# A change to a kernel

A Trainium2 kernel in raw Bass. Each change is traced through the code before it is run; then its result is given, and at the end why.

## The inputs

From the reference program:

~~~python
kernel_name = 'mk_adj_resnorm_d4_adj_r2_ca4e2f'
~~~

The reference program's inputs, by name, type and shape:

~~~text
x: float32 [1354, 256]
adj: float32 [1354, 1354]
L0_gnn_weight: float32 [256, 256]
L1_gnn_W_sa: float32 [256, 256]
L1_gnn_a_sa: float32 [1, 512]
L1_gnn_W_gcnb: float32 [256, 256]
L1_gnn_b_gcnb: float32 [256]
L1_gnn_Wa: float32 [1, 512]
L1_gnn_ba: float32 [1]
L1_gnn_Wb: float32 [1, 512]
L1_gnn_bb: float32 [1]
L2_gnn_W: float32 [256, 256]
L2_gnn_b: float32 [256]
L3_gnn_W_stack: float32 [2, 256, 512]
~~~

## The kernel

This version passes the check below. Parts that the changes do not touch are left out, as marked.

~~~python
from contextlib import ExitStack
import concourse.bass as bass
from concourse import mybir
F32 = mybir.dt.float32
BF16 = mybir.dt.bfloat16
F32R = mybir.dt.float32r
ALU = mybir.AluOpType
ACT = mybir.ActivationFunctionType
AX = mybir.AxisListType
P = 128
BANK = 512
LN_EPS = 1e-5
ATTN_EPS = 1e-5
SLOPE = 0.01
MASKED = -3.0e38
class Count:
    def __init__(self, sem):
        self.sem = sem
class Own:
    def __init__(self, eng, sem):
        self.eng, self.sem, self.n = eng, sem, 0
    def mark(self, ins):
        self.n += 1
        ins.then_inc(self.sem, 1)
        return self.n
    def link(self, ins):
        self.eng.wait_ge(self.sem, self.mark(ins))
def gnn_stack(nc, x, adj, w0, w_sa, a_sa, w_gcn, b_gcn, wa, ba, wb, bb, w2, b2, w3, out):
    N, D = x.shape
    T = -(-N // P)
    FULL = N // P
    TAIL = N - FULL * P
    NP = T * P
    KD = D // P
    assert D == 2 * P and T - FULL == 1 and w3.shape[0] == 2
    CH = [(c, min(c + BANK, N)) for c in range(0, N, BANK)]
    NC = len(CH)
    EB = BANK // P
    BANKS_T = -(-T // EB)
    RING = 4
    MASKS = 6
    PARTS = 3
    XW = [6, 7, 3, 4, 5, 6]
    QB = [(0, 1), (2, 3), (5, 0), (0, 1), (0, 1), (2, 3)]
    SB = [0, 1, 4]
    G = 2 * NC
    LEAD_S = 4
    CROSS = 2 * EB
    WB = [5, 7, 5, 7, 5, 7, 5, 7, 5, 6, 5]
    XB = [5, 2, 3]
    FIN4 = {0: 0, 4: 1, 8: 2}
    FIN5 = {0: 3, 5: 4, 10: 5}
    def kk(k):
        return P if k < FULL else TAIL
    def grp(g):
        return g * EB, min(g * EB + EB, T)
    ctx = ExitStack()
    with ctx:
        ctx.enter_context(nc.allow_non_contiguous_dma(reason="weight vectors as columns"))
        def sb(name, shape, dt=F32):
            return ctx.enter_context(nc.sbuf_tensor(name, shape, dt))
        def sem(name):
            return Count(ctx.enter_context(nc.semaphore(name)))
        adjT = sb("adjT", [P, T, NP])
        x_all = sb("x_all", [P, T, D])
        xs = sb("xs", [P, 2, D])
        vbuf = sb("vbuf", [P, 4, D])
        ident = sb("ident", [P, P])
        identb = sb("identb", [P, P], BF16)
        ones = sb("ones", [P, P])
        GATE = -(-KD * (D + 2) * 4 // 32) * 32
        old = sb("old", [P, GATE // 4 + 3 * KD * D])
        old_base = nc.sbuf_base - GATE - 12 * KD * D
        def early(name, offset, shape):
            return nc.alloc_sbuf_tensor_at(name, shape, F32, offset=old_base + offset)
        Wg = early("Wg", 0, [P, KD, D + 2])
        Wsa = early("Wsa", GATE, [P, KD, D])
        ubc = early("ubc", GATE + 4 * KD * D, [P, 2, D])
        wabc = early("wabc", GATE + 8 * KD * D, [P, 2, D])
        rm = early("rm", 0, [P, 2, BANK])
        es = early("es", 8 * BANK, [P, 2, BANK])
        W2 = sb("W2", [P, KD, D])
        W2_base = nc.sbuf_base - KD * D * 4
        W3 = sb("W3", [P, 2, KD, 2 * D])
        W3_base = nc.sbuf_base - 16 * KD * D
        ucol = sb("ucol", [P, 2, KD])
        b1b = sb("b1b", [P, D])
        b2b = sb("b2b", [P, D])
        babb = sb("babb", [P, 2])
        nsl = sb("nsl", [P, T])
        nsr = sb("nsr", [P, T])
        xdot = sb("xdot", [P, T, 2])
        attraw = sb("attraw", [P, T, 2])
        att_t = sb("att_t", [P, T, 2])
        att = sb("att", [P, T, 2])
        dg = sb("dg", [P, 4, P])
        deg = sb("deg", [P, T])
        rowdeg = sb("rowdeg", [P, T])
        rdeg = sb("rdeg", [P, T])
        brow = sb("brow", [P, T])
        dent = sb("dent", [P, T])
        coef = sb("coef", [P, T])
        nhalf = sb("nhalf", [P, 1])
        stats = sb("stats", [P, 4, 6])
        mv = sb("mv", [P, 4, 2])
        veps = sb("veps", [P, 4, 1])
        rstd = sb("rstd", [P, 4, 1])
        rden = sb("rden", [P, G, EB])
        idle = sb("idle", [P, 1])
        negmax = sb("negmax", [P, EB])
        dots = sb("dots", [P, 2, D])
        dots_base = nc.sbuf_base - 8 * D
        LONG = NP * 4
        SLOT = T * D * 4
        FEAT = -(-T * 2 * (D + 2) * 4 // 32) * 32
        at_e, at_z = 0, FEAT
        at_h, at_x, at_p = at_z + SLOT, at_z + 2 * SLOT, at_z + 3 * SLOT
        at_n = at_p + SLOT
        at_s = at_n + LONG
        at_m = at_s + LONG
        at_g = at_m + 3 * LONG
        at_w = at_g + 2 * NP * 2
        END = at_w + 2 * KD * D * 4
        sb("arena", [P, END // 4])
        base = nc.sbuf_base - END
        def at(name, offset, shape, dt=F32):
            return nc.alloc_sbuf_tensor_at(name, shape, dt, offset=base + offset)
        adj_rows = at("adj_rows", 0, [P, 3, NP])
        hi = at("hi", 3 * LONG, [P, PARTS, T, P], F32R)
        lo = at("lo", 6 * LONG, [P, PARTS, T, P], F32R)
        xw = at("xw", 9 * LONG, [P, T, D], F32R)
        pos = at("pos", 11 * LONG, [P, T, D], BF16)
        posT = at("posT", 12 * LONG, [P, KD, NP], BF16)
        KB = 2 * KD * D
        w0n = at("w0n", 13 * LONG, [P, KD, D])
        w0s = at("w0s", 13 * LONG + 2 * KB, [P, KD, D], BF16)
        w0neg = at("w0neg", 13 * LONG + 3 * KB, [P, KD, D], BF16)
        w0T = at("w0T", 13 * LONG + 4 * KB, [P, KD, D], BF16)
        a_b = at("a_b", 14 * LONG, [P, 2 * D])
        Ub = at("Ub", 14 * LONG + 8 * D, [P, 2, KD, P])
        eb = at("eb", at_e, [P, RING, NP])
        xhl = at("xhl", at_e, [P, T, 2, D], F32R)
        zT = at("zT", at_z, [P, KD, NP])
        bias2 = at("bias2", at_z, [P, T, D])
        rows2 = at("rows2", at_h, [P, 2, NP])
        hT = at("hT", at_h, [P, KD, NP])
        cT = at("cT", at_h, [P, KD, NP])
        xb = at("xb", at_x, [P, T, D])
        xp5 = at("xp5", at_p, [P, T, D])
        nslb = at("nslb", at_n, [P, NP])
        esumb = at("esumb", at_s, [P, NP])
        mask_at = [at_m + b * LONG for b in range(3)] + [at_n, at_g, at_s]
        maskT = [at(f"maskT{b}", o, [P, NP], F32R) for b, o in enumerate(mask_at)]
        signs = at("signs", at_g, [P, 2, NP], BF16)
        M3 = at("M3", at_w, [P, 2, KD, D])
        W3T = at("W3T", at_e + 3 * LONG + 8 * D, [P, 2, KD, D])
        Wh = [at("Wh0", 0, [P, T, D]), at("Wh1", at_h, [P, T, D])]
        xT = [at("xT0", SLOT, [P, KD, NP]), at("xT1", at_z, [P, KD, NP])]
        QT = at("QT", at_x, [P, KD, NP])
        ST = [at("ST0", at_p, [P, T, BANK]), at("ST1", at_m, [P, T, BANK]), at("ST2", 0, [P, T, BANK])]
        rdb = nc.alloc_sbuf_tensor_at("rdb", [P, BANK], F32, offset=dots_base)
        dgd = nc.alloc_sbuf_tensor_at("dgd", [P, EB, P], F32, offset=W2_base)
        x1a = nc.alloc_sbuf_tensor_at("x1a", [P, CROSS, D], F32, offset=W3_base)
        x1b = at("x1b", at_w, [P, T - CROSS, D])
        psum = ctx.enter_context(nc.psum_tensor("psum", [P, 8, BANK], F32))
        def bank(b, lo_=0, hi_=BANK):
            return psum[:, b, lo_:hi_]
        def bankb(b):
            return psum[:, b, :].bitcast(BF16)
# ... lines 170 to 185 left out
            def __init__(s, n):
                s.var_ready, s.rstd_ready, s.x_ready = sem(n + "_var_ready"), sem(n + "_rstd_ready"), sem(n + "_x_ready")
        NA, NB, NM = Norm("binary"), Norm("attn"), Norm("mean")
# ... lines 189 to 204 left out
        C = Ready
# ... lines 206 to 214 left out
        NG = Norm("gat")
        block = ctx.enter_context(nc.Block())
        def chunk(g):
            c0, c1 = CH[g % NC]
            return c0, c1, c1 - c0
        def buf(g):
            return ST[2] if g == G - 1 else ST[g % 2]
        def sums_of(g):
            return vbuf[:, :, :].rearrange("p (k a) n -> p k (a n)", k=KD)[:, :, 0:chunk(g)[2]]
        def x1n(i):
            return x1a[:, i, :] if i < CROSS else x1b[:, i - CROSS, :]
        def tiles(g):
            c0, c1, _ = chunk(g)
            return range(c0 // P, -(-c1 // P))
        def tiles_to(g):
            return sum(len(tiles(n)) for n in range(g))
        @block.sync
        def _(sp):
            def load_rows(i):
                if i >= 3:
                    sp.wait_ge(adjT_turned.sem, (i - 2) * BANKS_T)
                sp.dma_start(adj_rows[:, i % 3, 0:N], adj[i * P:(i + 1) * P, :]).then_inc(adj_in[i % 3].sem, 16)
            load_rows(0)
            for g in range(BANKS_T):
                t0, t1 = grp(g)
                t1 = min(t1, FULL)
                sp.dma_start(x_all[:, t0:t1, :], x[t0 * P:t1 * P, :].rearrange("(t p) d -> p t d", p=P)).then_inc(x_in[g].sem, 16)
            sp.wait_ge(pads_zero.sem, 1)
# ... lines 243 to 270 left out
        def _(pool):
# ... lines 272 to 292 left out
            def rsqrt(nm, i):
                r = kk(i)
                pool.wait_ge(nm.var_ready.sem, i + 1)
                nc.gpsimd.tensor_tensor(rstd[0:r, i % 4, :], veps[0:r, i % 4, :], nhalf[0:r, :], ALU.pow)\
                    .then_inc(nm.rstd_ready.sem, 1)
# ... lines 298 to 312 left out
            def low_half(i):
                r = kk(i)
                pool.wait_ge(xh_ready.sem, i + 1)
                nc.gpsimd.tensor_tensor(xhl[0:r, i, 1, :], x_all[0:r, i, :], xhl[0:r, i, 0, :], ALU.subtract)\
                    .then_inc(xl_ready.sem, 1)
            def add_bias2(i):
                r = kk(i)
                pool.wait_ge(b2_scaled.sem, i + 1)
                nc.gpsimd.tensor_tensor(bias2[0:r, i, :], bias2[0:r, i, :], x_all[0:r, i, :], ALU.add).then_inc(xb2_ready.sem, 1)
# ... lines 322 to 342 left out
            for j in range(T):
                add_probs(4, j)
                if j - 2 in FIN4:
                    rsqrt(NG, FIN4[j - 2])
            for j in range(T):
                add_probs(5, j)
                if j in FIN5:
                    rsqrt(NG, FIN5[j])
            for i in range(len(FIN4) + len(FIN5), T):
                rsqrt(NG, i)
        @block.scalar
        def _(act):
            own = Own(act, act_own.sem)
            act.dma_start(w0n[:, :, :], w0.rearrange("(k p) d -> p k d", p=P)).then_inc(w0_in.sem, 16)
            def adj_evac(i):
                if i >= PARTS:
                    act.wait_ge(agga_done.sem, i - PARTS + 1)
                for g in range(BANKS_T):
                    k0, k1 = grp(g)
                    act.wait_ge(adjT_turned.sem, i * BANKS_T + g + 1)
                    src = bank((i % 2) * BANKS_T + g, 0, (k1 - k0) * P).rearrange("p (k n) -> p k n", n=P)
                    nc.scalar.activation(adjT[:, k0:k1, i * P:(i + 1) * P], src, ACT.Copy)
                    nc.scalar.activation(hi[:, i % PARTS, k0:k1, :], src, ACT.Copy).then_inc(adjT_banks_read.sem, 1)
# ... lines 366 to 379 left out
            def degree(n, rows, src, dst):
                act.wait_ge(act_own.sem, own.mark(nc.scalar.activation(signs[0:rows, n % 2, 0:N], src, ACT.Sign)))
                nc.scalar.activation(signs[0:rows, n % 2, 0:N], signs[0:rows, n % 2, 0:N], ACT.Square,
                                     accum_out=dst).then_inc(deg_ready.sem, 1)
            def col_degree(j):
                r = kk(j)
                degree(j, r, adjT[0:r, j, 0:N], deg[0:r, j:j + 1])
            def row_degree(i):
                r = kk(i)
                act.wait_ge(rows2_in[i % 2].sem, 16 * (i // 2 + (2 if r < P else 1)))
                degree(i, r, rows2[0:r, i % 2, 0:N], rowdeg[0:r, i:i + 1])
            def exp_scores(j):
                r = kk(j)
                act.wait_ge(score_ready.sem, j + 1)
                nc.scalar.activation(eb[0:r, j % RING, 0:N], eb[0:r, j % RING, 0:N], ACT.Exp).then_inc(exp_ready.sem, 1)
# ... lines 395 to 430 left out
            def w3T_evac(l):
                if l == 1:
                    act.wait_ge(m3_ps.sem, 1)
                for half in range(2):
                    act.wait_ge(w3_turned.sem, 2 * l + half + 1)
                    nc.scalar.activation(W3T[:, half, :, :], bank(half).rearrange("p (k n) -> p k n", k=KD),
                                         ACT.Copy).then_inc(w3T_ready.sem, 1)
            def m3_evac(l):
                act.wait_ge(m3_ps.sem, l + 1)
                nc.scalar.activation(M3[:, l, :, :], bank(2).rearrange("p (k n) -> p k n", k=KD),
                                     ACT.Copy).then_inc(m3_ready.sem, 1)
            def gate(i):
                r = kk(i)
                act.wait_ge(gate_in.sem, i + 1)
                nc.scalar.activation(vbuf[0:r, i % 4, :], vbuf[0:r, i % 4, :], ACT.Tanh, scale=0.5).then_inc(gate_ready.sem, 1)
            def high_half(i):
                r = kk(i)
                act.wait_ge(NB.x_ready.sem, i + 1)
                nc.scalar.activation(xhl[0:r, i, 0, :], x_all[0:r, i, :], ACT.Copy).then_inc(xh_ready.sem, 1)
            def scale_b2(i):
                r = kk(i)
                if i == 0:
                    act.wait_ge(rdeg_ready.sem, 1)
                    act.wait_ge(bias_in.sem, 16 * 6)
                nc.scalar.activation(bias2[0:r, i, :], b2b[0:r, :], ACT.Copy, scale=brow[0:r, i:i + 1]).then_inc(b2_scaled.sem, 1)
# ... lines 456 to 470 left out
            def xT_evac(i):
                r = kk(i)
                act.wait_ge(c_turned.sem, i + 1)
                nc.scalar.activation(xT[0][:, :, i * P:i * P + r], bank(2 + i % 2, 0, KD * P)
                                     .rearrange("p (k n) -> p k n", k=KD)[:, :, 0:r], ACT.Copy).then_inc(C.xT_ready.sem, 1)
            def wh_evac(i):
                r = kk(i)
                act.wait_ge(wh_done.sem, i + 1)
                nc.scalar.activation(Wh[0][0:r, i, :], psum[0:r, 5, 0:D], ACT.Copy).then_inc(C.proj_ready.sem, 1)
            def q_evac(g):
                c0, c1, w = chunk(g)
                for m in range(KD):
                    act.wait_ge(q_done.sem, g * KD + m + 1)
                    nc.scalar.activation(QT[:, m, c0:c1], bank(QB[g][m], 0, w), ACT.Copy).then_inc(qT_ready.sem, 1)
            def st_copy(g, j):
                r, w = kk(j), chunk(g)[2]
                n = g * T + j
                act.wait_ge(rm_step.sem, n + 1)
                if j == 0 and g >= 2:
                    act.wait_ge(sum_done.sem, min(g - 1, NC))
                if j == 0 and g == G - 1:
                    act.wait_ge(xT1_ready.sem, NC)
                nc.scalar.activation(buf(g)[0:r, j, 0:w], psum[0:r, SB[n % 3], 0:w], ACT.Copy).then_inc(st_ready.sem, 1)
            def max_diag(g):
                act.wait_ge(negmax_ready.sem, g + 1)
                if g >= 1:
                    act.wait_ge(max_ready.sem, g)
                for n, i in enumerate(tiles(g)):
                    r = kk(i)
                    nc.scalar.activation(dg[0:r, n, :], ident[0:r, :], ACT.Copy, scale=negmax[0:r, n:n + 1]).then_inc(dgm_ready.sem, 1)
            def exp_probs(g, j):
                r, w = kk(j), chunk(g)[2]
                act.wait_ge(sub_done.sem, g * T + j + 1)
                nc.scalar.activation(buf(g)[0:r, j, 0:w], buf(g)[0:r, j, 0:w], ACT.Exp).then_inc(prob_ready.sem, 1)
            def wh1_evac(i):
                r = kk(i)
                act.wait_ge(wh1_done.sem, i + 1)
                nc.scalar.activation(Wh[1][0:r, i, :], psum[0:r, WB[i], 0:D], ACT.Copy).then_inc(wh1_ready.sem, 1)
            def den_diag(g):
                act.wait_ge(rden_ready.sem, g + 1)
                if g >= 1:
                    act.wait_ge(rden_spread.sem, g)
                for n, i in enumerate(tiles(g)):
                    r = kk(i)
                    nc.scalar.activation(dgd[0:r, n, :], ident[0:r, :], ACT.Copy, scale=rden[0:r, g, n:n + 1]).then_inc(dgd_ready.sem, 1)
            def rdb_evac(g):
                w = chunk(g)[2]
                act.wait_ge(rden_spread.sem, g + 1)
                if g >= 1:
                    act.wait_ge(gat_read.sem, g)
                nc.scalar.activation(rdb[:, 0:w], bank(6, 0, w), ACT.Copy).then_inc(rdb_ready.sem, 1)
            def x1_copy(i):
                r = kk(i)
                act.wait_ge(x1_turned.sem, i + 1)
                if i == 0:
                    act.wait_ge(wh1_done.sem, T)
                    act.wait_ge(qT_ready.sem, KD * G)
                nc.scalar.activation(x1n(i)[0:r, :], psum[0:r, XB[i % 3], 0:D], ACT.Copy).then_inc(x1n_ready.sem, 1)
            for s in range(T + 1):
                if s < T:
                    xT_evac(s)
                if s >= 1:
                    wh_evac(s - 1)
                if s == 6:
                    q_evac(0)
                if s >= 7:
                    st_copy(0, s - 7)
            for j in range(T - 6, T):
                st_copy(0, j)
            q_evac(1)
            max_diag(0)
            q_evac(2)
            def both(g, s):
                st_copy(g + 1, s)
                if s + 2 < T:
                    exp_probs(g, s + 2)
            def turnover(g, last):
                exp_probs(g + 1, 0)
                exp_probs(g + 1, 1)
                den_diag(g)
                for s in range(last):
                    both(g + 1, s)
                    if s == 1:
                        rdb_evac(g)
            exp_probs(0, 0)
            exp_probs(0, 1)
            for s in range(T):
                both(0, s)
            max_diag(1)
            turnover(0, T)
            max_diag(2)
            q_evac(3)
            turnover(1, CROSS)
            exp_probs(2, T - 1)
            q_evac(4)
            den_diag(2)
            wh1_evac(0)
            wh1_evac(1)
            rdb_evac(2)
            for i in range(2, CROSS):
                wh1_evac(i)
            for j in range(CROSS, T):
                st_copy(3, j)
            q_evac(5)
            max_diag(3)
            wh1_evac(CROSS)
            wh1_evac(CROSS + 1)
            exp_probs(3, 0)
            exp_probs(3, 1)
            for s in range(T):
                both(3, s)
                if s == 0:
                    wh1_evac(T - 1)
                else:
                    x1_copy(s - 1)
            x1_copy(T - 1)
            max_diag(4)
            exp_probs(4, 0)
            exp_probs(4, 1)
            for s in range(T):
                both(4, s)
            max_diag(5)
            for j in range(T):
                exp_probs(5, j)
        @block.vector
        def _(dve):
            own = Own(dve, dve_own.sem)
            own.link(nc.vector.memset(x_all[:, FULL, :], 0.0))
            nc.vector.memset(adj_rows[:, :, N:NP], 0.0).then_inc(pads_zero.sem, 1)
            nc.vector.memset(rdeg[:, :], 0.0)
            nc.vector.memset(attraw[:, :, :], 0.0)
            nc.vector.memset(xdot[:, :, :], 0.0)
            own.link(nc.vector.memset(Ub[:, :, :, :], 0.0))
            dve.wait_ge(w0_in.sem, 16)
            own.link(nc.vector.tensor_scalar(w0neg[:, :, :], w0n[:, :, :], 0.0, None, ALU.is_lt))
            nc.vector.scalar_tensor_tensor(out=w0s[:, :, :], in0=w0n[:, :, :], scalar=0.0, in1=w0neg[:, :, :],
                                           op0=ALU.is_gt, op1=ALU.subtract).then_inc(w0_signed.sem, 1)
            def lower_bits(i, groups=range(BANKS_T)):
                for g in groups:
                    k0, k1 = grp(g)
                    dve.wait_ge(adjT_banks_read.sem, BANKS_T * i + g + 1)
                    last = nc.vector.tensor_tensor(lo[:, i % PARTS, k0:k1, :], adjT[:, k0:k1, i * P:(i + 1) * P], hi[:, i % PARTS, k0:k1, :],
                                                   ALU.subtract)
                    if g == BANKS_T - 1:
                        last.then_inc(lo_ready.sem, 1)
            def positive(g):
                t0, t1 = grp(g)
                dve.wait_ge(x_in[g].sem, 48 if g == BANKS_T - 1 else 16)
                nc.vector.tensor_scalar(pos[:, t0:t1, :], x_all[:, t0:t1, :], 0.0, None, ALU.is_gt).then_inc(pos_ready.sem, 1)
            positive(0)
            positive(1)
            lower_bits(0)
            positive(2)
            for t0 in range(0, T, 2):
                t1 = min(t0 + 2, T)
                dve.wait_ge(xw_ps.sem, t0 // 2 + 1)
                nc.vector.tensor_copy(xw[:, t0:t1, :], bank(XW[t0 // 2], 0, (t1 - t0) * D).rearrange("p (t n) -> p t n", n=D))\
                    .then_inc(xw_ready.sem, 1)
            lower_bits(1)
            dve.wait_ge(a_in.sem, 16)
            dve.wait_ge(w_in.sem, 16 * 2)
            for half in range(2):
                for k in range(KD):
                    own.link(nc.vector.tensor_tensor_reduce(out=dots[:, 0, :], in0=Wsa[:, k, :],
                                                            in1=a_b[:, half * D:(half + 1) * D], scale=-1.0, scalar=0.0,
                                                            op0=ALU.mult, op1=ALU.add, accum_out=ucol[:, half, k:k + 1]))
            for half in range(2):
                for k in range(KD):
                    nc.vector.tensor_scalar(Ub[:, half, k, :], Ub[:, half, k, :], ucol[:, half, k:k + 1], None, ALU.add)\
                        .then_inc(ub_ready.sem, 1)
            def norm_stats(nm, i, v):
                r = kk(i)
                own.link(nc.vector.bn_stats(stats[0:r, i % 4, :], v))
                nc.vector.memset(idle[:, :], 0.0)
                own.link(nc.vector.bn_aggr(mv[0:r, i % 4, :], stats[0:r, i % 4, :]))
                nc.vector.tensor_scalar(veps[0:r, i % 4, :], mv[0:r, i % 4, 1:2], LN_EPS, None, ALU.add).then_inc(nm.var_ready.sem, 1)
            def norm_apply(nm, i, v):
                r = kk(i)
                dve.wait_ge(nm.rstd_ready.sem, i + 1)
                nc.vector.tensor_scalar(x_all[0:r, i, :], v, mv[0:r, i % 4, 0:1], rstd[0:r, i % 4, :], ALU.subtract,
                                        ALU.mult).then_inc(nm.x_ready.sem, 1)
            def finish_a(i):
                r = kk(i)
                dve.wait_ge(agga_done.sem, i + 1)
                n = own.mark(nc.vector.scalar_tensor_tensor(out=vbuf[0:r, i % 4, :], in0=psum[0:r, 6 + i % 2, 0:D], scalar=0.0,
                                                            in1=x_all[0:r, i, :], op0=ALU.max, op1=ALU.add))
                dve.wait_ge(dve_own.sem, n)
                norm_stats(NA, i, vbuf[0:r, i % 4, :])
            def dot(n, i, vec, dst):
                r = kk(i)
                if n >= 2:
                    dve.wait_ge(dots_done.sem, n - 1)
                nc.vector.tensor_tensor_reduce(out=dots[0:r, n % 2, :], in0=x_all[0:r, i, :], in1=vec[0:r, :], scale=1.0, scalar=0.0,
                                               op0=ALU.mult, op1=ALU.add, accum_out=dst[0:r, :]).then_inc(dots_done.sem, 1)
            def left_dot(i):
                dve.wait_ge(NA.x_ready.sem, i + 1)
                dot(i, i, ubc[:, 0, :], nsl[:, i:i + 1])
            for i in range(T):
                finish_a(i)
                if i == 0:
                    dve.wait_ge(ubc_ps.sem, 1)
                    nc.vector.tensor_copy(ubc[:, :, :], bank(7).rearrange("p (h n) -> p h n", h=2)).then_inc(ubc_ready.sem, 1)
                    dve.wait_ge(ubc_ready.sem, 1)
                else:
                    left_dot(i - 1)
                if i + 2 < T:
                    lower_bits(i + 2, range(0, 1))
                norm_apply(NA, i, vbuf[0:kk(i), i % 4, :])
                if i + 2 < T:
                    lower_bits(i + 2, range(1, BANKS_T))
            left_dot(T - 1)
            for i in range(T):
                dot(T + i, i, ubc[:, 1, :], nsr[:, i:i + 1])
            dve.wait_ge(dots_done.sem, 2 * T)
            def scores(j):
                r = kk(j)
                e = eb[0:r, j % RING, 0:N]
                if j >= RING:
                    dve.wait_ge(h_step.sem, j - RING + 1)
                    dve.wait_ge(den_added.sem, j - RING + 1)
                own.link(nc.vector.tensor_scalar(e, adjT[0:r, j, 0:N], 0.0, MASKED, ALU.is_equal, ALU.mult))
                if j == 0:
                    dve.wait_ge(nslb_ready.sem, NC)
                own.link(nc.vector.scalar_tensor_tensor(out=e, in0=nslb[0:r, 0:N], scalar=nsr[0:r, j:j + 1], in1=e,
                                                        op0=ALU.add, op1=ALU.add))
                nc.vector.scalar_tensor_tensor(out=e, in0=e, scalar=SLOPE, in1=e, op0=ALU.mult, op1=ALU.min)\
                    .then_inc(score_ready.sem, 1)
            def zp_evac(i):
                r = kk(i)
                dve.wait_ge(zp_done.sem, i + 1)
                nc.vector.tensor_tensor(xb[0:r, i, :], psum[0:r, 6 + i % 2, 0:D], b1b[0:r, :], ALU.add)
                nc.vector.tensor_tensor(attraw[0:r, i, :], psum[0:r, 6 + i % 2, D:D + 2], xdot[0:r, i, :], ALU.add)\
                    .then_inc(zp_read.sem, 1)
            def mean_mask(j):
                r = kk(j)
                if j >= MASKS:
                    dve.wait_ge(c_step.sem, j - MASKS + 1)
                nc.vector.tensor_scalar(maskT[j % MASKS][0:r, 0:N], adjT[0:r, j, 0:N], 0.0, None, ALU.not_equal)\
                    .then_inc(mask_ready.sem, 1)
# ... lines 710 to 751 left out
            def attn_sum(i):
                r = kk(i)
                dve.wait_ge(hp_done.sem, i + 1)
                nc.vector.scalar_tensor_tensor(out=vbuf[0:r, i % 4, :], in0=psum[0:r, 6 + i % 2, 0:D], scalar=coef[0:r, i:i + 1],
                                               in1=xb[0:r, i, :], op0=ALU.mult, op1=ALU.add).then_inc(gate_in.sem, 1)
            def attn_out(i):
                r = kk(i)
                v = vbuf[0:r, i % 4, :]
                dve.wait_ge(gate_ready.sem, i + 1)
                if i == 0:
                    dve.wait_ge(xp5_ready.sem, T)
                own.link(nc.vector.scalar_tensor_tensor(out=v, in0=v, scalar=0.5, in1=xp5[0:r, i, :], op0=ALU.mult, op1=ALU.add))
                norm_stats(NB, i, v)
# ... lines 765 to 773 left out
            def mean_out(i):
                r = kk(i)
                v = vbuf[0:r, i % 4, :]
                dve.wait_ge(xb2_ready.sem, i + 1)
                dve.wait_ge(cp_done.sem, i + 1)
                own.link(nc.vector.scalar_tensor_tensor(out=v, in0=psum[0:r, 6 + i % 2, 0:D], scalar=rdeg[0:r, i:i + 1],
                                                        in1=bias2[0:r, i, :], op0=ALU.mult, op1=ALU.add))
                norm_stats(NM, i, v)
            for i in range(T + 1):
                if i < T:
                    mean_out(i)
                if i >= 1:
                    norm_apply(NM, i - 1, vbuf[0:kk(i - 1), (i - 1) % 4, :])
            def run_max(g, j):
                r, w, n = kk(j), chunk(g)[2], g * T + j
                m, src = rm[0:r, g % 2, 0:w], psum[0:r, SB[n % 3], 0:w]
                dve.wait_ge(s_done.sem, n + 1)
                if j == 0:
                    if g >= 2:
                        dve.wait_ge(max_turned.sem, g - 1)
                    nc.vector.tensor_copy(m, src).then_inc(rm_step.sem, 1)
                else:
                    dve.wait_ge(rm_step.sem, n)
                    nc.vector.tensor_tensor(m, src, m, ALU.max).then_inc(rm_step.sem, 1)
            def max_reduce(g):
                dve.wait_ge(max_turned.sem, g + 1)
                if g >= 1:
                    dve.wait_ge(dgm_ready.sem, tiles_to(g))
                whole = [i for i in tiles(g) if kk(i) == P]
                last = nc.vector.tensor_reduce(negmax[:, 0:len(whole)], bank(6, 0, len(whole) * P).rearrange("p (t n) -> p t n", n=P),
                                               AX.X, ALU.max, negate=True)
                if len(whole) < len(tiles(g)):
                    n = len(whole)
                    last = nc.vector.tensor_reduce(negmax[0:TAIL, n:n + 1], psum[0:TAIL, 6, n * P:(n + 1) * P], AX.X, ALU.max, negate=True)
                last.then_inc(negmax_ready.sem, 1)
            def soft_step(g, j):
                c0, c1, w = chunk(g)
                if j < T:
                    r = kk(j)
                    if j == 0:
                        dve.wait_ge(max_ready.sem, g + 1)
                    dve.wait_ge(st_ready.sem, g * T + j + 1)
                    nc.vector.tensor_tensor(buf(g)[0:r, j, 0:w], buf(g)[0:r, j, 0:w], psum[0:r, 7, 0:w], ALU.add).then_inc(sub_done.sem, 1)
                if j >= 2:
                    r = kk(j - 2)
                    dve.wait_ge(es_added.sem, g * T + j - 1)
                    nc.vector.tensor_tensor(buf(g)[0:r, j - 2, 0:w], buf(g)[0:r, j - 2, 0:w], adjT[0:r, j - 2, c0:c1], ALU.mult)\
                        .then_inc(pt_ready.sem, 1)
            def rden_cols(g):
                dve.wait_ge(gat_den.sem, g + 1)
                whole = [n for n in tiles(g) if kk(n) == P]
                n = len(whole)
                last = nc.vector.reciprocal(rden[:, g, 0:n], bank(6, 0, n))
                if n < len(tiles(g)):
                    last = nc.vector.reciprocal(rden[0:TAIL, g, n:n + 1], psum[0:TAIL, 6, n:n + 1])
                last.then_inc(rden_ready.sem, 1)
            def scale_t(g):
                w = chunk(g)[2]
                t = sums_of(g)
                if g >= 1:
                    dve.wait_ge(xT1_ready.sem, g)
                dve.wait_ge(rdb_ready.sem, g + 1)
                dve.wait_ge(sum_done.sem, g + 1)
                nc.vector.tensor_tensor(t, psum[:, 2:2 + KD, 0:w], rdb[:, 0:w].unsqueeze(1).to_broadcast([P, KD, w]), ALU.mult)\
                    .then_inc(gat_read.sem, 1)
            def add_t(g):
                c0, c1, _ = chunk(g)
                dve.wait_ge(gat_read.sem, g + 1)
                nc.vector.tensor_tensor(sums_of(g), sums_of(g), xT[0][:, :, c0:c1], ALU.add).then_inc(t_ready.sem, 1)
            def leaky_t(g):
                c0, c1, _ = chunk(g)
                t = sums_of(g)
                dve.wait_ge(t_ready.sem, g + 1)
                nc.vector.scalar_tensor_tensor(out=xT[1][:, :, c0:c1], in0=t, scalar=SLOPE, in1=t, op0=ALU.mult, op1=ALU.max)\
                    .then_inc(xT1_ready.sem, 1)
            def finish_n(i):
                r, g = kk(i), NC + (i * P) // BANK
                n = i - tiles(g)[0]
                v = vbuf[0:r, i % 4, :]
                if n == 0:
                    rden_cols(g)
                    dve.wait_ge(rden_ready.sem, g + 1)
                dve.wait_ge(x1n_ready.sem, i + 1)
                dve.wait_ge(sum_done.sem, NC + i + 1)
                nc.vector.scalar_tensor_tensor(out=v, in0=psum[0:r, 2 + i % 2, 0:D], scalar=rden[0:r, g, n:n + 1],
                                               in1=x1n(i)[0:r, :], op0=ALU.mult, op1=ALU.add).then_inc(gat_read.sem, 1)
                dve.wait_ge(gat_read.sem, NC + i + 1)
                own.link(nc.vector.scalar_tensor_tensor(out=v, in0=v, scalar=SLOPE, in1=v, op0=ALU.mult, op1=ALU.max))
                own.link(nc.vector.tensor_tensor(v, v, x_all[0:r, i, :], ALU.add))
                norm_stats(NG, i, v)
            def finish_out(i):
                r = kk(i)
                if i >= 2:
                    dve.wait_ge(out_done[i % 2].sem, 16 * (i // 2))
                dve.wait_ge(NG.rstd_ready.sem, i + 1)
                nc.vector.tensor_scalar(xs[0:r, i % 2, :], vbuf[0:r, i % 4, :], mv[0:r, i % 4, 0:1], rstd[0:r, i % 4, :], ALU.subtract,
                                        ALU.mult).then_inc(out_ready.sem, 1)
            for j in range(T):
                run_max(0, j)
            max_reduce(0)
            def both(g, s):
                run_max(g + 1, s)
                soft_step(g, s + 2)
            def turnover(g, last):
                soft_step(g + 1, 0)
                soft_step(g + 1, 1)
                rden_cols(g)
                for s in range(last):
                    both(g + 1, s)
                    if s == 1:
                        scale_t(g)
                    if s == 2:
                        add_t(g)
                        leaky_t(g)
            soft_step(0, 0)
            soft_step(0, 1)
            for s in range(T):
                both(0, s)
            max_reduce(1)
            turnover(0, T)
            max_reduce(2)
            turnover(1, CROSS)
            for s in range(CROSS + 2, T + 2):
                soft_step(2, s)
            rden_cols(2)
            scale_t(2)
            add_t(2)
            leaky_t(2)
            for j in range(CROSS, T):
                run_max(3, j)
            max_reduce(3)
            soft_step(3, 0)
            soft_step(3, 1)
            for s in range(T):
                both(3, s)
            max_reduce(4)
            soft_step(4, 0)
            soft_step(4, 1)
            for s in range(T):
                both(4, s)
                if s in FIN4:
                    finish_n(FIN4[s])
                if s - 1 in FIN4:
                    finish_out(FIN4[s - 1])
            max_reduce(5)
            for s in range(T + 2):
                soft_step(5, s)
                if s in FIN5:
                    finish_n(FIN5[s])
                if s - 1 in FIN5:
                    finish_out(FIN5[s - 1])
            first = len(FIN4) + len(FIN5)
            for i in range(first, T):
                finish_n(i)
                if i > first:
                    finish_out(i - 1)
            finish_out(T - 1)
        @block.tensor
        def _(pe):
            pe.wait_ge(ident_ready.sem, 2)
            def adj_turn(i):
                if i == FULL:
                    pe.wait_ge(adj_in_tail.sem, 32)
                else:
                    pe.wait_ge(adj_in[i % 3].sem, 16 * (i // 3 + 1))
                for g in range(BANKS_T):
                    k0, k1 = grp(g)
                    if i == 1:
                        pe.wait_ge(xw_ready.sem, 3 + g)
                    if i >= 2:
                        pe.wait_ge(adjT_banks_read.sem, (i - 2) * BANKS_T + g + 1)
                    for k in range(k0, k1):
                        last = nc.tensor.transpose(bank((i % 2) * BANKS_T + g, (k - k0) * P, (k - k0 + 1) * P),
                                                   adj_rows[:, i % 3, k * P:(k + 1) * P], ident[:, :])
                    last.then_inc(adjT_turned.sem, 1)
            pe.wait_ge(pads_zero.sem, 1)
            adj_turn(0)
            pe.wait_ge(w0_signed.sem, 1)
            w0T_v = bankb(7)[:, 0:KD * D].rearrange("p (k n) -> p k n", k=KD)
            for o in range(KD):
                for k in range(KD):
                    last = nc.tensor.transpose(w0T_v[:, k, o * P:(o + 1) * P], w0s[:, o, k * P:(k + 1) * P], identb[:, :])
            last.then_inc(w0T_ps.sem, 1)
            def turn_pos(g):
                t0, t1 = grp(g)
                pe.wait_ge(pos_ready.sem, g + 1)
                for t in range(t0, t1):
                    for k in range(KD):
                        c = k * EB * P + (t - t0) * P
                        last = nc.tensor.transpose(bankb(3 + g)[:, c:c + P], pos[:, t, k * P:(k + 1) * P], identb[:, :])
                last.then_inc(pos_ps.sem, 1)
            def mul_pos(g):
                t0, t1 = grp(g)
                pe.wait_ge(posT_ready.sem, g + 1)
                if g == 0:
                    pe.wait_ge(w0T_ready.sem, 1)
                for t in range(t0, t1):
                    if t // 2 == 5:
                        pe.wait_ge(xw_ready.sem, 1)
                    for k in range(KD):
                        last = nc.tensor.matmul(bank(XW[t // 2], (t % 2) * D, (t % 2 + 1) * D), posT[:, k, t * P:(t + 1) * P],
                                                w0T[:, k, :], start=(k == 0), stop=(k == KD - 1))
                    if t % 2 or t == T - 1:
                        last.then_inc(xw_ps.sem, 1)
            turn_pos(0)
            turn_pos(1)
            mul_pos(0)
            turn_pos(2)
            mul_pos(1)
            mul_pos(2)
            adj_turn(1)
            def agg_a(i):
                r = kk(i)
                pe.wait_ge(lo_ready.sem, i + 1)
                if i == 0:
                    pe.wait_ge(xw_ready.sem, -(-T // 2))
                if i == 1:
                    pe.wait_ge(ubc_ready.sem, 1)
                if i >= 2:
                    pe.wait_ge(NA.var_ready.sem, i - 1)
                for k in range(T):
                    for part in (hi, lo):
                        last = nc.tensor.matmul(psum[0:r, 6 + i % 2, 0:D], part[0:kk(k), i % PARTS, k, 0:r], xw[0:kk(k), k, :],
                                                start=(k == 0 and part is hi), stop=(k == T - 1 and part is lo))
                last.then_inc(agga_done.sem, 1)
            for i in range(T):
                agg_a(i)
                if i == 0:
                    pe.wait_ge(ub_ready.sem, 2 * KD)
                    for half in range(2):
                        for k in range(KD):
                            last = nc.tensor.matmul(bank(7, half * D + k * P, half * D + (k + 1) * P), Ub[:, half, k, :],
                                                    ident[:, :], start=True, stop=True)
                    last.then_inc(ubc_ps.sem, 1)
                if i + 2 < T:
                    adj_turn(i + 2)
            def z_part(j):
                r = kk(j)
                pe.wait_ge(NA.x_ready.sem, j + 1)
                if j == 0:
                    pe.wait_ge(adjT_banks_read.sem, BANKS_T * T)
                for c, (c0, c1) in enumerate(CH):
                    for m in range(KD):
                        last = nc.tensor.matmul(bank(c * KD + m, 0, c1 - c0), x_all[0:r, j, m * P:(m + 1) * P],
                                                adjT[0:r, j, c0:c1], start=(j == 0), stop=(j == T - 1))
                        if j == T - 1:
                            last.then_inc(z_done.sem, 1)
            def spread_left(c):
                c0, c1 = CH[c]
                if c == 0:
                    pe.wait_ge(NA.x_ready.sem, T)
                if c == 2:
                    pe.wait_ge(nslb_ready.sem, 1)
                for i in range(c0 // P, -(-c1 // P)):
                    r = kk(i)
                    pe.wait_ge(dg_ready.sem, i + 1)
                    last = nc.tensor.matmul(bank(6 + c % 2, i * P - c0, i * P - c0 + r), ones[0:r, :], dg[0:r, i % 4, 0:r],
                                            start=True, stop=True)
                    last.then_inc(dg_used.sem, 1)
            def denominators(tiles):
                if tiles[0] == 0:
                    pe.wait_ge(zp_read.sem, T)
                    pe.wait_ge(den_added.sem, T)
                for i in tiles:
                    r = kk(i)
                    last = nc.tensor.matmul(psum[0:r, 7, i:i + 1], esumb[:, i * P:i * P + r], ones[:, 0:1], start=True, stop=True)
                if tiles[-1] == T - 1:
                    last.then_inc(den_ps.sem, 1)
            def h_part(j):
                r = kk(j)
                pe.wait_ge(exp_ready.sem, j + 1)
                for c, (c0, c1) in enumerate(CH):
                    for m in range(KD):
# ... lines 1047 to 1050 left out
                        if j == T - 1:
                            last.then_inc(h_done.sem, 1)
                            n = c * KD + m
                            denominators(range(2 * n, min(2 * n + 2, T)))
                if j < T - 1:
                    last.then_inc(h_step.sem, 1)
# ... lines 1057 to 1121 left out
            def mul_w3(l):
                pe.wait_ge(w3T_ready.sem, 2 * l + 2)
                if l == 1:
                    pe.wait_ge(m3_ready.sem, 1)
                for m in range(KD):
                    for e in range(KD):
                        last = nc.tensor.matmul(bank(2, m * D, (m + 1) * D), W3T[:, 0, e, m * P:(m + 1) * P], W3T[:, 1, e, :],
                                                start=(e == 0), stop=(e == KD - 1))
                last.then_inc(m3_ps.sem, 1)
            LEAD = 3
# ... lines 1132 to 1163 left out
            def wh_mean(i):
                r = kk(i)
                pe.wait_ge(C.xT_ready.sem, i + 1)
                if i >= 1:
                    pe.wait_ge(C.proj_ready.sem, i)
                for k in range(KD):
                    last = nc.tensor.matmul(psum[0:r, 5, 0:D], xT[0][:, k, i * P:i * P + r], W3[:, 0, k, 0:D],
                                            start=(k == 0), stop=(k == KD - 1))
                last.then_inc(wh_done.sem, 1)
            def q_mul(g):
# ... lines 1174 to 1192 left out
                for m in range(KD):
# ... lines 1194 to 1196 left out
                    last.then_inc(q_done.sem, 1)
            def s_tile(g, j):
                l, r, n = g // NC, kk(j), g * T + j
                c0, c1, w = chunk(g)
                if j == 0:
                    pe.wait_ge(qT_ready.sem, KD * (g + 1))
                if l == 0:
                    pe.wait_ge(C.xT_ready.sem, j + 1)
                else:
                    pe.wait_ge(xT1_ready.sem, (j * P) // BANK + 1)
                if n >= 3:
                    pe.wait_ge(st_ready.sem, n - 2)
                if g == 1 and j == 1:
                    pe.wait_ge(qT_ready.sem, KD * 3)
                if g == NC and j == CROSS + 1:
                    pe.wait_ge(qT_ready.sem, KD * 5)
                for k in range(KD):
                    last = nc.tensor.matmul(psum[0:r, SB[n % 3], 0:w], xT[l][:, k, j * P:j * P + r], QT[:, k, c0:c1],
                                            start=(k == 0), stop=(k == KD - 1))
                last.then_inc(s_done.sem, 1)
            def max_turn(g):
                pe.wait_ge(rm_step.sem, T * (g + 1))
                if g >= 1:
                    pe.wait_ge(negmax_ready.sem, g)
                if g == 0:
                    pe.wait_ge(NM.var_ready.sem, T)
                if g == NC + 1:
                    pe.wait_ge(wh1_ready.sem, T)
                if g >= 2:
                    pe.wait_ge(rdb_ready.sem, 1 if g == 2 else NC)
                if g == G - 1:
                    pe.wait_ge(rden_ready.sem, NC + 1)
                for n, i in enumerate(tiles(g)):
                    r = kk(i)
                    last = nc.tensor.transpose(psum[0:r, 6, n * P:(n + 1) * P], rm[:, g % 2, n * P:n * P + r], ident[:, :])
                last.then_inc(max_turned.sem, 1)
            def max_spread(g):
                if g >= 1:
                    pe.wait_ge(sub_done.sem, T * g)
                    if g == NC:
                        pe.wait_ge(wh1_ready.sem, CROSS)
                else:
                    pe.wait_ge(NM.var_ready.sem, T)
                for n, i in enumerate(tiles(g)):
                    r = kk(i)
                    pe.wait_ge(dgm_ready.sem, tiles_to(g) + n + 1)
                    last = nc.tensor.matmul(bank(7, n * P, n * P + r), ones[0:r, :], dg[0:r, n, 0:r], start=True, stop=True)
                last.then_inc(max_ready.sem, 1)
# ... lines 1245 to 1258 left out
            def den(g):
                pe.wait_ge(es_added.sem, T * (g + 1))
                pe.wait_ge(negmax_ready.sem, [2, 3, 3, 5, 6, 6][g])
                if g >= 1:
                    pe.wait_ge(rdb_ready.sem, min(g, NC))
                if g > NC:
                    pe.wait_ge(rden_ready.sem, g)
                for n, i in enumerate(tiles(g)):
                    r = kk(i)
                    last = nc.tensor.matmul(psum[0:r, 6, n:n + 1], es[:, g % 2, n * P:n * P + r], ones[:, 0:1], start=True, stop=True)
                last.then_inc(gat_den.sem, 1)
            def spread_rden(g):
                for n, i in enumerate(tiles(g)):
                    r = kk(i)
                    pe.wait_ge(dgd_ready.sem, tiles_to(g) + n + 1)
                    last = nc.tensor.matmul(bank(6, n * P, n * P + r), ones[0:r, :], dgd[0:r, n, 0:r], start=True, stop=True)
                last.then_inc(rden_spread.sem, 1)
# ... lines 1276 to 1279 left out
                    pe.wait_ge(wh1_ready.sem, i - 1)
                else:
                    pe.wait_ge(qT_ready.sem, KD * NC)
                    pe.wait_ge(sub_done.sem, NC * T)
                if WB[i] == 6:
                    pe.wait_ge(negmax_ready.sem, NC + 1)
                for k in range(KD):
                    last = nc.tensor.matmul(psum[0:r, WB[i], 0:D], xT[1][:, k, i * P:i * P + r], W3[:, 1, k, 0:D],
                                            start=(k == 0), stop=(k == KD - 1))
                last.then_inc(wh1_done.sem, 1)
            def turn_x1(i):
                r = kk(i)
                pe.wait_ge(xT1_ready.sem, NC)
                if i == 0:
                    pe.wait_ge(wh1_ready.sem, T)
                    pe.wait_ge(qT_ready.sem, KD * G)
                if i >= 3:
                    pe.wait_ge(x1n_ready.sem, i - 2)
                for k in range(KD):
                    last = nc.tensor.transpose(psum[0:r, XB[i % 3], k * P:(k + 1) * P],
                                               xT[1][:, k, i * P:i * P + r], ident[:, :])
                last.then_inc(x1_turned.sem, 1)
            def sum_n(i, j0, j1):
                r, g = kk(i), NC + (i * P) // BANK
                n = i - tiles(g)[0]
                if j0 == 0:
                    pe.wait_ge(gat_read.sem, NC + max(i - 1, 0))
                if i == 0:
                    pe.wait_ge(x1n_ready.sem, T)
                for j in range(j0, j1):
                    q = kk(j)
                    if n == 0:
                        pe.wait_ge(pt_ready.sem, g * T + j + 1)
                    last = nc.tensor.matmul(psum[0:r, 2 + i % 2, 0:D], buf(g)[0:q, j, n * P:n * P + r], Wh[1][0:q, j, :],
                                            start=(j == 0), stop=(j == T - 1))
                    if j == T - 1:
                        last.then_inc(sum_done.sem, 1)
            for i in range(4):
                c_proj(i)
            for s in range(T + 1):
                if s < T:
                    turn_mean(s)
                if s + 4 < T:
                    c_proj(s + 4)
                if s >= 1:
                    wh_mean(s - 1)
                if s == 6:
                    q_mul(0)
                if s >= 7:
                    s_tile(0, s - 7)
            for j in range(T - 6, T):
                s_tile(0, j)
            q_mul(1)
            max_turn(0)
            q_mul(2)
            s_tile(1, 0)
            max_spread(0)
            for s in range(1, LEAD_S):
                s_tile(1, s)
            for j in range(T):
                sum_t(0, j)
                if j + LEAD_S < T:
                    s_tile(1, j + LEAD_S)
                if j == T - LEAD_S:
                    max_turn(1)
                if j == T - 2:
                    max_spread(1)
            den(0)
            for s in range(LEAD_S):
                s_tile(2, s)
                if s == 1:
                    spread_rden(0)
            for j in range(T):
                sum_t(1, j)
                if j + LEAD_S < T:
                    s_tile(2, j + LEAD_S)
                if j == T - LEAD_S:
                    max_turn(2)
                if j == T - 2:
                    max_spread(2)
                    q_mul(3)
            den(1)
            for s in range(LEAD_S):
                s_tile(3, s)
                if s == 1:
                    spread_rden(1)
            for j in range(T):
                sum_t(2, j)
                if 2 <= j < CROSS - LEAD_S + 2:
                    s_tile(3, j + LEAD_S - 2)
            den(2)
            q_mul(4)
            wh1(0)
            spread_rden(2)
            for i in range(1, CROSS):
                wh1(i)
            for j in range(CROSS, T):
                s_tile(3, j)
            q_mul(5)
            max_turn(3)
            wh1(CROSS)
            wh1(CROSS + 1)
            max_spread(3)
            for j in range(T):
                s_tile(4, j)
                if j == 0:
                    wh1(T - 1)
                else:
                    turn_x1(j - 1)
            turn_x1(T - 1)
            max_turn(4)
            sum_n(0, 0, T)
            max_spread(4)
            den(3)
            for i in range(1, EB):
                for n in range(4):
                    sum_n(i, 3 * n, min(3 * n + 3, T))
                    if 4 * (i - 1) + n < T:
                        s_tile(5, 4 * (i - 1) + n)
            max_turn(5)
            sum_n(4, 0, 6)
            max_spread(5)
            sum_n(4, 6, T)
            den(4)
            for i in range(5, CROSS):
                sum_n(i, 0, T)
            den(5)
            for i in range(CROSS, T):
                sum_n(i, 0, T)
_INS = ['x', 'adj', 'L0_gnn_weight', 'L1_gnn_W_sa', 'L1_gnn_a_sa', 'L1_gnn_W_gcnb', 'L1_gnn_b_gcnb', 'L1_gnn_Wa',
        'L1_gnn_ba', 'L1_gnn_Wb', 'L1_gnn_bb', 'L2_gnn_W', 'L2_gnn_b', 'L3_gnn_W_stack']
def kernel(**inputs):
    import numpy as _np
    import concourse.bacc as _bacc
    from concourse import mybir as _mybir
    from concourse.bass_utils import run_bass_kernel_spmd as _run
    nc = _bacc.Bacc("TRN2", target_bir_lowering=False, num_devices=1)
    arrays, args = {}, []
    for name in _INS:
        a = _np.ascontiguousarray(inputs[name])
        arrays[f"in_{name}_dram"] = a
        args.append(nc.dram_tensor(f"in_{name}_dram", a.shape, _mybir.dt.from_np(a.dtype), kind="ExternalInput").ap())
    out = nc.dram_tensor("out_0_dram", inputs["x"].shape, _mybir.dt.float32, kind="ExternalOutput").ap()
    gnn_stack(nc, *args, out)
    r = _run(nc, [arrays], core_ids=[0])
    return r.results[0]["out_0_dram"]
~~~

## The check

Each version is built for the chip and then run in the instruction-level simulator with its race detector on. The run must end, and the outputs must be finite and agree with the reference within bounds. A version can fail by a data race, a semaphore race, a deadlock, NaN or inf, wrong values, a read of memory that it has not written, or a refusal by the build. The simulator fills memory that was never written with NaN and refuses most reads of bytes that still belong to an earlier tile.

## Change 1, to the kernel above

~~~diff
--- before.py
+++ after.py
@@ -48,8 +48,8 @@
     CROSS = 2 * EB
     WB = [5, 7, 5, 7, 5, 7, 5, 7, 5, 6, 5]
     XB = [5, 2, 3]
-    FIN4 = {0: 0, 4: 1, 8: 2}
-    FIN5 = {0: 3, 5: 4, 10: 5}
+    FIN4 = {1: 0, 4: 1, 8: 2}
+    FIN5 = {0: 3, 2: 4, 6: 5, 10: 6}
     def kk(k):
         return P if k < FULL else TAIL
     def grp(g):
@@ -585,11 +585,16 @@
                     x1_copy(s - 1)
             x1_copy(T - 1)
             max_diag(4)
+            st_copy(5, 0)
+            st_copy(5, 1)
             exp_probs(4, 0)
             exp_probs(4, 1)
             for s in range(T):
-                both(4, s)
-            max_diag(5)
+                if s + 2 < T:
+                    st_copy(5, s + 2)
+                    exp_probs(4, s + 2)
+                if s == T - 3:
+                    max_diag(5)
             for j in range(T):
                 exp_probs(5, j)
         @block.vector
@@ -907,15 +912,20 @@
             for s in range(T):
                 both(3, s)
             max_reduce(4)
+            run_max(5, 0)
+            run_max(5, 1)
             soft_step(4, 0)
             soft_step(4, 1)
             for s in range(T):
-                both(4, s)
+                if s + 2 < T:
+                    run_max(5, s + 2)
+                soft_step(4, s + 2)
+                if s == T - 3:
+                    max_reduce(5)
                 if s in FIN4:
                     finish_n(FIN4[s])
                 if s - 1 in FIN4:
                     finish_out(FIN4[s - 1])
-            max_reduce(5)
             for s in range(T + 2):
                 soft_step(5, s)
                 if s in FIN5:
@@ -1387,17 +1397,21 @@
                 else:
                     turn_x1(j - 1)
             turn_x1(T - 1)
+            sum_n(0, 0, 2)
             max_turn(4)
-            sum_n(0, 0, T)
+            s_tile(5, 0)
+            sum_n(0, 2, 5)
             max_spread(4)
+            s_tile(5, 1)
+            sum_n(0, 5, T)
             den(3)
             for i in range(1, EB):
-                for n in range(4):
-                    sum_n(i, 3 * n, min(3 * n + 3, T))
-                    if 4 * (i - 1) + n < T:
-                        s_tile(5, 4 * (i - 1) + n)
+                for n in range(3):
+                    sum_n(i, 4 * n, min(4 * n + 4, T))
+                    s_tile(5, 3 * i - 1 + n)
+            sum_n(4, 0, 2)
             max_turn(5)
-            sum_n(4, 0, 6)
+            sum_n(4, 2, 6)
             max_spread(5)
             sum_n(4, 6, T)
             den(4)
~~~

### Trace

1. Hunks in order.
 - `FIN4` becomes {1: 0, 4: 1, 8: 2} and `FIN5` becomes {0: 3, 2: 4, 6: 5, 10: 6}. These steer `finish_n`, `finish_out` and Pool's `rsqrt(NG, ..)`.
 - ACT: `st_copy(5, 0)` and `st_copy(5, 1)` move before `exp_probs(4, 0)`. The loop copies score tile s+2, and `max_diag(5)` moves to s == T-3. Touched: ST[2], banks 0/1/4, `st_ready`, `dgm_ready`, `dg`.
 - DVE: `run_max(5, 0)` and `run_max(5, 1)` precede the soft steps. The loop runs `run_max(5, s+2)`, and `max_reduce(5)` moves inside at s == T-3, before the FIN4 tests. Touched: rm[1], bank 6, `negmax`, `rm_step`, `negmax_ready`.
 - PE: `sum_n(0)` is split around `max_turn(4)`, `s_tile(5, 0)`, `max_spread(4)` and `s_tile(5, 1)`. The inner loop has three trips, and `sum_n(4, 0, 2)` now precedes `max_turn(5)`. Touched: banks 0-4, 6 and 7.

2. Constants. `WB` has 11 entries, and `wh1` is called for 0..9 and T-1 against waits on T counts, so T = 11. CROSS = 8, `negmax_ready`'s list has six entries, G = 6 and NC = 3. Chunks have 4, 4 and 3 tiles. T-3 = 8.

3. Coverage on PE. For i = 1..3 and n = 0..2, `s_tile(5, 3 * i - 1 + n)` gives 2,3,4 / 5,6,7 / 8,9,10. Together with 0 and 1 that is all eleven, once each and in order. `sum_n(i, 4 * n, min(4 * n + 4, T))` covers 0-4, 4-8 and 8-11. `sum_n(0)` covers 0-2, 2-5 and 5-11. `sum_n(4)` covers 0-2, 2-6 and 6-11. Closed.

4. Can `sum_n(0, 0, 2)` start before `max_turn(4)`? It waits `gat_read` >= 3 (the three `scale_t`), `x1n_ready` >= 11, and `pt_ready` >= 34 and 35, which come from `soft_step(3, 2)` and `soft_step(3, 3)`. None needs `max_turn(4)`: ACT reaches `x1_copy(T - 1)` before `max_diag(4)`. The open group is in bank 2 and `max_turn(4)` writes bank 6. By the Trainium skill's PSUM page the start flag clears bits in its own bank only, so the sum in bank 2 survives. Closed.

5. Does bank 6 stay ordered early on? `max_turn(4)` waits `rm_step` 55, `negmax_ready` 4, `wh1_ready` 11 and `rdb_ready` 3. `den(3)` waits `negmax_ready` 5, set by `max_reduce(4)`, so that read is over. `max_turn(5)` waits `rden_ready` 4, so `rden_cols(3)` has read. The lines in `den` and `max_turn` close this.

6. Do the first moved score tiles progress? `s_tile(5, 0)` has n = 55 and waits `st_ready` 53, from `st_copy(4, 8)`. `run_max(5, 0)` waits `s_done` 56 and `max_turned` 4, the last reader of rm[1]. `s_tile(5, 1)` sits behind `max_spread(4)`, which waits `dgm_ready` up to 19 from `max_diag(4)`. That follows `negmax_ready` 5, and `max_reduce(4)` comes before `run_max(5, 0)` on DVE. `st_copy(5, 0)` waits `rm_step` 56, `sum_done` 3 and `xT1_ready` 3. ST[2] spans 22528 bytes from arena offset 0, over Wh0 and xT0. The `sum_done` wait covers the Wh0 reads and `xT1_ready` covers the `add_t` reads. Progress holds.

7. DVE loop, first trips. s=0: `run_max(5, 2)` needs `s_tile(5, 2)`, after `den(3)` and `sum_n(1, 0, 4)`, whose `gat_read` wait is 3. It is met. s=1: `run_max(5, 3)` needs `s_done` 59, and that tile waits `st_ready` 56 = `st_copy(5, 0)`. It is met. Then `finish_n(0)` waits `gat_den` 4 and `sum_done` 4, both issued already, and raises `gat_read` to 4. s=2: `finish_out(0)` needs Pool's `rsqrt(NG, 0)` after `add_probs(4, 3)`. The printed feeding steps for probability tile 3 are already issued; `add_probs` itself is left out.

8. Middle trips. s=3: `run_max(5, 5)` needs `s_tile(5, 5)` after `sum_n(2, 0, 4)`, which waits `gat_read` 4, present. s=4: `run_max(5, 6)`, then `finish_n(1)` waits `sum_done` 5, giving `gat_read` 5. s=6: `run_max(5, 8)` needs `s_tile(5, 8)` after `sum_n(3, 0, 4)`, which waits `gat_read` 5, present. s=7 takes tile 9.

9. Trip s=8 on DVE. The order is `run_max(5, 10)`, `soft_step(4, 10)`, then `if s == T - 3: max_reduce(5)`, and only afterwards `if s in FIN4: finish_n(FIN4[s])`, which is `finish_n(2)`. `run_max(5, 10)` is fed by `s_tile(5, 10)`, the last item of PE's i = 3 trip, so `rm_step` reaches 66. `max_reduce(5)` begins with `dve.wait_ge(max_turned.sem, g + 1)`, that is `max_turned` >= 6. Who raises the sixth? Only `max_turn(5)` on PE.

10. What stands before `max_turn(5)` on PE? The new `sum_n(4, 0, 2)`. With j0 == 0 it issues `pe.wait_ge(gat_read.sem, NC + max(i - 1, 0))`, that is 3 + 3 = 6. The increments of `gat_read` are `scale_t(0..2)` (3) and `finish_n(i)`, one each. After `finish_n(0)` and `finish_n(1)` it stands at 5. The sixth comes from `finish_n(2)`, which is behind `max_reduce(5)` in DVE's stream.

11. Could another engine break this? `gat_read` appears with `then_inc` only in `scale_t` and `finish_n`, both in the vector block, and all three `scale_t` calls are spent. `sum_t` and `add_probs` are partly left out, but a PE or Pool helper cannot move `finish_n(2)` ahead of a wait in the DVE stream. PE holds at `gat_read` >= 6 with 5, while DVE holds at `max_turned` >= 6 with 5. Each needs the other. The old order had `max_turn(5)` before any part of `sum_n(4)`, and `max_reduce(5)` after `finish_n(2)`; either one alone would have avoided the cycle.

12. Remaining places. ACT's `max_diag(5)` waits `negmax_ready` 6 and stalls too, behind the same cycle. The FIN5 numbering gives 3, 4, 5, 6 and the tail starts at 3 + 4 = 7, with Pool using the same counts. `den(4)` and `den(5)` are never reached.

13. Weighing. Steps 4 to 8 show no unordered access before the stall. The cycle of steps 9 to 11 rests only on printed lines and fixed counts, so it is met on every schedule. The forecast is a hang: the PE at the wait in `sum_n(4, 0, 2)` and the DVE at the wait in `max_reduce(5)`.

Verdict before the run: it deadlocks (chance of passing: 2 in 100).

### Result

The version deadlocked.

~~~text
DeadlockException: Deadlock detected!
simulate(): machine quiescent with 6 timeline(s) still parked — deadlock:
  Core 0: DVE waits for PE, PE waits for DVE.
  Core 0: DVE is stuck at I-2654 (EventSemaphore, just before kernel.py:808): max_turned (Sem194) is 5 and must be >= 6. PE I-4647 (Matmult, kernel.py:1241) would add 1, but comes 7 instructions after I-4637, where PE is stuck.
  Core 0: PE is stuck at I-4637 (EventSemaphore, just before kernel.py:1323): gat_read (Sem204) is 5 and must be >= 6. DVE I-2659 (TensorScalarPtr, kernel.py:863) would add 1, but comes 4 instructions after I-2654, where DVE is stuck; 8 more instructions would add to it.
  Core 0: ACT is stuck at I-1362 (EventSemaphore, just before kernel.py:500): negmax_ready (Sem195) is 5 and must be >= 6. DVE I-2656 (TensorReduce, kernel.py:812) would add 1, but comes 2 instructions after I-2654, where DVE is stuck.
  Core 0: PL is stuck at I-535 (TensorTensor, kernel.py:296): gat_var_ready (Sem216) is 2 and must be >= 3. DVE I-2670 (TensorScalarPtr, kernel.py:651) would add 1, but comes 10 instructions after I-2654, where DVE is stuck; 8 more instructions would add to it.
  Core 0: SP is stuck at I-158 (DMACopy, kernel.py:267): out_ready (Sem215) is 2 and must be >= 3. DVE I-2675 (TensorScalarPtr, kernel.py:874) would add 1, but comes 13 instructions after I-2654, where DVE is stuck; 8 more instructions would add to it.
~~~

## Trying a fix

Steps 9 to 11 found this cycle: DVE waits for `max_turned` 6 with 5, PE for `gat_read` 6 with 5. The repair must free one wait. Issuing `max_turn(5)` before any of `sum_n(4)` does so, and keeps `max_reduce(5)` early on DVE.

~~~diff
--- before.py
+++ after.py
@@ -1410,7 +1410,6 @@
                     sum_n(i, 4 * n, min(4 * n + 4, T))
                     s_tile(5, 3 * i - 1 + n)
-            sum_n(4, 0, 2)
             max_turn(5)
-            sum_n(4, 2, 6)
+            sum_n(4, 0, 6)
             max_spread(5)
             sum_n(4, 6, T)
~~~

`max_turn(5)` needs `rm_step` 66, `negmax_ready` 5, `rdb_ready` 3 and `rden_ready` 4, none of them behind `max_reduce(5)`. `finish_n(2)` then raises `gat_read` to 6 for `sum_n(4)`. The risk is the FIN5 part, which never ran: `finish_n(4)` at s = 2 needs `gat_den` 5, and `den(4)` follows `max_spread(5)`, which needs only trip 8's work. Counts up to `finish_n(10)` also close. The left-out Pool and SP lines leave a small doubt. Chance of passing: 92 in 100.

The patched version passed the check.

The run confirms that the cycle is gone and that the FIN5 part and the tail finish; the patched version was not run on a chip. The patch cures the fault. It gives up the piece `sum_n(4, 0, 2)` ahead of `max_turn(5)` and keeps the other moves, none of which was tested alone. Calling `finish_n(2)` before `max_reduce(5)` on DVE is another place to mend, not run.

## Why change 1 failed

The rule comes from the code: each engine's stream stops at its wait, so an increment behind that wait cannot help to satisfy it. Before the change, `max_turn(5)` stood ahead of all of `sum_n(4)`, and `max_reduce(5)` behind `finish_n(2)`. A chip would hang too; the Trainium skill's page on debugging hangs names an unsatisfiable set of semaphore waits as a cause.

The trace in hindsight. The forecast of a hang was right, and steps 9 to 11 decided it; they hold. The recount of other steps holds as well: `rm_step` 66, `dgm_ready` 19, `st_ready` 53 and 56, ST[2] 11 * 512 * 4 = 22528 bytes. Step 7 left `add_probs` open; the first result settles its progress, since Pool is stuck in `rsqrt(NG, 2)`, which it issues only after `add_probs(4, 10)`. Step 6's cover of the Wh0 reads by `sum_done` rests on `sum_t`, whose body is not printed; the patched version passed with that wait unchanged. ACT's stall, foretold in step 12, is in the message.

To carry over. When a piece of accumulation is hoisted on one engine and a reduction on another, list for each moved wait the call that gives its last increment, and check that this call is not behind a wait, direct or through other engines, for work that stands after the moved wait in its own stream. The first piece of a split call, here `sum_n(4, 0, 2)`, carries the entry wait of the whole call with it.
